# A change to a kernel

A Trainium2 kernel in raw Bass. Each change is traced through the code before it is run; then its result is given, and at the end why.

## The inputs

From the reference program:

~~~python
kernel_name = 'mk_audio_tower_d1_tok_audfeat512_r4_466a31'
~~~

The reference program's inputs, by name, type and shape:

~~~text
x: float32 [8, 750, 128]
L0_tok_W1: float32 [128, 512]
L0_tok_b1: float32 [512]
L0_tok_W2: float32 [512, 512]
L0_tok_b2: float32 [512]
L0_tok_W3: float32 [512, 1]
L0_tok_b3: float32 [1]
L0_attn_norm_w: float32 [1, 1, 128]
L0_attn_w_qkv: float32 [128, 1536]
L0_attn_mem_kv: float32 [2, 8, 64, 8]
L0_attn_w_out: float32 [512, 128]
L0_attn_b_out: float32 [128]
L0_attn_out_norm_w: float32 [1, 1, 128]
L0_ffn_switch_w: float32 [16, 128]
L0_ffn_switch_b: float32 [16]
L0_ffn_expert_w: float32 [16, 128, 128]
L0_ffn_expert_b: float32 [16, 128]
~~~

## The kernel

This version passes the check below. Parts that the changes do not touch are left out, as marked.

~~~python
from contextlib import ExitStack
import numpy as np
import concourse.bass as bass
from concourse import mybir
F32 = mybir.dt.float32
F32R = mybir.dt.float32r
BF16 = mybir.dt.bfloat16
U32 = mybir.dt.uint32
I32 = mybir.dt.int32
ALU = mybir.AluOpType
ACT = mybir.ActivationFunctionType
AX = mybir.AxisListType
class Counted:
    def __init__(self, sem, per):
        self.sem, self.per = sem, per
    def count(self, b, k):
        return b * self.per + k
def after(eng, counted, b, k):
    eng.wait_ge(counted.sem, counted.count(b, k))
def audio_tower(nc, x, W1, b1, W2, b2, W3, b3, norm_w, w_qkv, mem_kv, w_out, b_out, out_norm_w,
                switch_w, switch_b, expert_w, expert_b, out):
    B, T, C = x.shape
    H = W1.shape[1]
    G = T // 2
    TP = 125
    TJ, GJ = T // TP, G // TP
# ... lines 27 to 29 left out
    HEADS, D = mem_kv.shape[1], mem_kv.shape[2]
    NM = mem_kv.shape[3]
    HID = HEADS * D
    PAIRS = HID // 128
# ... lines 34 to 38 left out
    E = switch_w.shape[0]
    CAP = int(1.2 * B * G / E)
    SLOT_ROWS = B - 2
    N = SLOT_ROWS * G
    TS = 120
    ROOM = 2 * TS
# ... lines 45 to 47 left out
    LAST = B - 1
    PRIOR = B - 2
    RING = 6
    with ExitStack() as ctx:
        def sb(name, shape, dt=F32):
            return ctx.enter_context(nc.sbuf_tensor(name, shape, dt))
        def counted(name, per):
            return Counted(ctx.enter_context(nc.semaphore(name)), per)
        def sem(name):
            return ctx.enter_context(nc.semaphore(name))
# ... lines 58 to 60 left out
        psB = [ctx.enter_context(nc.psum_tensor(f"psB{i}", [128, 512], F32)) for i in range(2)]
        psC = [ctx.enter_context(nc.psum_tensor(f"psC{i}", [128, 512], F32)) for i in range(4)]
        ident = sb("ident", [128, 128])
        ones = sb("ones", [128, 128])
# ... lines 65 to 90 left out
        ebr = sb("ebr", [128, E, C])
# ... lines 92 to 109 left out
        A = sb("A", [TP, TJ, G])
# ... lines 111 to 115 left out
        xn = sb("xn", [TP, GJ, C])
# ... lines 117 to 127 left out
        rk = sb("rk", [128, PAIRS])
# ... lines 129 to 133 left out
        osq = sb("osq", [TP, GJ, C])
# ... lines 135 to 145 left out
        rm = sb("rm", [TP, GJ])
# ... lines 147 to 164 left out
        ya = h1[0:TS].rearrange("p k i t -> p (k i t)")[:, 0:E * C].rearrange("p (e c) -> p e c", e=E)
        yb = A[0:TS].rearrange("p j g -> p (j g)")[:, 0:E * C].rearrange("p (e c) -> p e c", e=E)
# ... lines 167 to 173 left out
        yg = [t.rearrange("p (j c) -> p j c", j=GJ) for t in homes]
        wide = (qT[:].rearrange("p j a t -> p (j a t)"), ek[:].rearrange("p a n -> p (a n)"),
                ewf[:].rearrange("p e c -> p (e c)"), ebr[:].rearrange("p e c -> p (e c)"))
        last_only = [t[:, i * G:(i + 1) * G] for t in wide for i in range(t.shape[1] // G)][0:E]
        ring = [t[:].rearrange("p j c -> p (j c)")[:, i * G:(i + 1) * G] for t in (xt_all, xs_all, dx_all) for i in range(2)]
        only = {PRIOR: [ring[e % RING] for e in range(E)], LAST: last_only}
        rmw = osq
        ohT = {PRIOR: neg_g[0:E, :], LAST: kT[0:E, 0, 0:G]}
        s_w1 = sem("s_w1"); s_b1 = sem("s_b1"); s_w2 = sem("s_w2"); s_w3 = sem("s_w3")
        s_wr = sem("s_wr")
        s_ident = sem("s_ident")
        s_const = sem("s_const")
        s_csel = sem("s_csel")
# ... lines 187 to 190 left out
        s_zero = sem("s_zero"); s_zfill = sem("s_zfill"); s_eb = sem("s_eb")
# ... lines 192 to 209 left out
        c_m = counted("c_m", 1); c_rk = counted("c_rk", 1); c_ms = counted("c_ms", 1)
        c_fin = counted("c_fin", 1); c_o = counted("c_o", 1); c_ss = counted("c_ss", 3); c_rs2 = counted("c_rs2", 1); c_ro = counted("c_ro", 2)
        c_on = counted("c_on", 3); c_h2 = counted("c_h2", 1)
        c_bn2 = counted("c_bn2", 3); c_mv2 = counted("c_mv2", 1); c_var2 = counted("c_var2", 1); c_rs3 = counted("c_rs3", 1); c_xf = counted("c_xf", 1)
        c_xft = counted("c_xft", 1); c_xfc = counted("c_xfc", 1); c_lg = counted("c_lg", 1); c_lb = counted("c_lb", 1)
        c_mx = counted("c_mx", 1); c_eq = counted("c_eq", 2); c_rm = counted("c_rm", 1); c_oh = counted("c_oh", 1)
        c_ls = counted("c_ls", 1); c_le = counted("c_le", 1); c_sume = counted("c_sume", 1); c_rp = counted("c_rp", 1)
        c_cnt = counted("c_cnt", 4); c_pos = counted("c_pos", 1); c_pp = counted("c_pp", 2)
# ... lines 218 to 229 stand in the diff
        def bank_lg(b):
            if row_is(b, PRIOR):
                return psA[1][:, G + 1:]
            return psC[3] if row_is(b, LAST) else psA[0]
        def bank_pos(b):
            return psA[1][:, G + 1 + GJ * E:] if row_is(b, PRIOR) else psC[1]
        def banks_dense(b):
            return (psC[0], psC[1], psC[3]) if row_is(b, LAST) else (psA[0], psB[0], psB[1])
        def bank_chosen(b):
            return psC[2] if row_is(b, LAST) else psA[1]
        def xf_turned(b):
            return W1f[:, 0:G] if row_is(b, LAST) else xfT[:]
        def row_is(b, row):
            return isinstance(b, int) and b == row
# ... lines 244 to 260 left out
        def before(b):
            return None if isinstance(b, int) and b == 0 else b - 1
# ... lines 263 to 276 left out
        def _(sp):
            def load_tokens(b, prev):
# ... lines 279 to 281 left out
                sp.dma_start(xt[:], x[bass.ds(b, 1)].rearrange("o (j p) c -> p (o j) c", p=TP)).then_inc(c_x.sem, 16)
# ... lines 283 to 289 left out
            sp.dma_start(W1f[:], W1).then_inc(s_w1, 16)
            load_tokens(0, None)
            sp.dma_start(b1c[:], b1.rearrange("(k p) -> p k", p=128), allow_slow_non_contiguous=True).then_inc(s_b1, 16)
            sp.dma_start(W2f, W2.rearrange("(k p) n -> p k n", p=128)).then_inc(s_w2, 16)
            for dst, src in ((b2r[:], b2.partition_broadcast(TP)), (W3r[:], W3.rearrange("h o -> (o h)").partition_broadcast(TP))):
                sp.dma_start(dst, src).then_inc(s_w3, 16)
            sp.wait_ge(s_zero, 1)
            load_next_tokens(0, None)
            for dst, src in ((b3r[:], b3.partition_broadcast(TP)),
# ... lines 299 to 306 left out
                sp.dma_start(dst, src, allow_slow_non_contiguous=True).then_inc(s_wr, 16)
            sp.wait_ge(s_zero, 2)
            for i in range(2):
                rows = SLOTS // 2
                sp.dma_start(slot_x[i * rows:(i + 1) * rows].rearrange("(p r) c -> p r c", p=TS), zero).then_inc(s_zfill, 16)
            load_tokens(1, 0)
            load_next_tokens(1, 0)
            sp.wait_ge(s_zfill, 32)
            sp.dma_start(ebr[:].rearrange("p e c -> p (e c)"),
                         expert_b.rearrange("e c -> (e c)").partition_broadcast(128)).then_inc(s_eb, 16)
# ... lines 317 to 319 left out
            after(sp, c_sct, SLOT_ROWS - 1, 48)
            after(sp, c_z, LAST, TJ)
            for i in range(2):
                part = slot_x[i * 8 * ROOM:(i + 1) * 8 * ROOM].rearrange("(e s) c -> s e c", s=ROOM)
                sp.dma_start(sx_a[:, 8 * i:8 * i + 8, :], part[0:TS]).then_inc(s_sx[i], 16)
# ... lines 325 to 333 stand in the diff
                sp.dma_start(out[b].rearrange("(j p) c -> p j c", p=TP), yg[b]).then_inc(s_out, 16)
            sp.wait_ge(s_out, 16 * B)
        @block.gpsimd
        def _(pool):
            pool.memset(ident[:], 0.0).then_inc(s_csel, 1)
            pool.wait_ge(s_csel, 1)
            pool.affine_select(out=ident[:], in_=ident[:], compare_op=ALU.not_equal, fill=1.0, base=0,
# ... lines 341 to 344 left out
            pool.memset(ebr[:], 0.0).then_inc(s_zero, 1)
            pool.memset(ones[:], 1.0).then_inc(s_csel, 1)
# ... lines 347 to 386 left out
            def norm2(b, prev):
                after(pool, c_ss, b, 3)
                if prev is not None:
                    after(pool, c_ro, prev, 1)
                pool.tensor_tensor(rs2[:, 0], ss[:], p_half, ALU.pow).then_inc(c_rs2.sem, 1)
            def norm3(b, prev):
                after(pool, c_var2, b, 1)
                if prev is not None:
                    after(pool, c_xf, prev, 1)
                pool.tensor_tensor(rs3[:, 1], rs3[:, 0], m_half, ALU.pow).then_inc(c_rs3.sem, 1)
            def counts(b, prev):
# ... lines 398 to 402 left out
                for j in range(GJ):
                    after(pool, c_cnt, b, j + 1)
                    pool.tensor_tensor(cnt[:, j + 1, :], cnt[:, j, :], oh[:, j, :], ALU.add).then_inc(c_cnt.sem, 1)
            def scatter(b, prev):
# ... lines 407 to 413 left out
                pool.tensor_scalar(place[:, 0], rm[:], -float(ROOM), float(SLOTS - 1), ALU.mult, ALU.add).then_inc(c_idx.sem, 1)
                after(pool, c_idx, b, 1)
                pool.tensor_tensor(place[:, 1], place[:, 0], pos[:], ALU.add).then_inc(c_idx.sem, 1)
# ... lines 417 to 421 left out
                pool.tensor_tensor(place[:, 4], place[:, 3], tok[:], ALU.add).then_inc(c_idx.sem, 1)
# ... lines 423 to 425 left out
                pool.tensor_scalar(tok[:], tok[:], float(G), None, ALU.add).then_inc(c_idx.sem, 1)
# ... lines 427 to 432 left out
            def step(m, f, k, r):
# ... lines 434 to 443 left out
                if k is not None:
                    norm3(k, before(k))
                    counts(k, before(k))
            def fetch(b):
                for j in range(GJ):
                    pool.indirect_dma_start(out=yg[b][:, j, :], out_offset=None, in_=slot_y,
# ... lines 450 to 468 stand in the diff
        def _(act):
            def copy(out_, in_):
                return nc.scalar.activation(out_, in_, ACT.Copy)
            def x_hi(b, prev, i):
# ... lines 473 to 475 left out
                copy(xTh[:, i, 0:HALF], psA[i][:, 0:HALF]).then_inc(c_xth.sem, 1)
            def gelu1(b, prev, i, k):
# ... lines 478 to 481 left out
                nc.scalar.activation(h1[:, k, i, :], psA[n % 2][:, 0:HP], ACT.Gelu, bias=b1c[:, k:k + 1]).then_inc(c_g1.sem, 1)
# ... lines 483 to 486 left out
            def take_h(b, prev):
# ... lines 488 to 491 left out
                copy(h[:].rearrange("p j c -> p (j c)"), bank_warp(b)[0:TP, 0:GJ * C]).then_inc(c_h.sem, 1)
            def xn_hi(b, prev):
# ... lines 494 to 496 left out
                copy(xh[:, 0:G], bank_xn(b)[:, 0:G]).then_inc(c_xh.sem, 1)
            def take_v(b, prev, j):
# ... lines 499 to 502 left out
                copy(v[0:n, j, :], bank_vq(b, j)[0:n, :]).then_inc(c_vc.sem, 1)
# ... lines 504 to 517 left out
            def take_kt(b, prev, j):
# ... lines 519 to 522 left out
                copy(kT[0:n, j, :], psC[j][0:n, :]).then_inc(c_kta.sem, 1)
            def take_qt(b, prev, j):
                after(act, c_qt, b, j + 1)
                if prev is not None:
                    after(act, c_fin, prev, 1)
                copy(qT[:, j, :, :].rearrange("p a t -> p (a t)"), psC[j][:, 0:PAIRS * TP]).then_inc(c_qtc.sem, 1)
            def take_ctx(b, prev):
                after(act, c_ctx, b, 1)
                if prev is not None:
                    after(act, c_m, prev, 1)
                copy(cbd[D:128, :, D:128], psC[0][D:128, :].rearrange("p (a d) -> p a d", a=PAIRS)[:, :, D:128]).then_inc(c_cba.sem, 1)
                if ends(b):
                    copy(cbd[0:D, :, 0:D], psC[0][0:D, :].rearrange("p (a d) -> p a d", a=PAIRS)[:, :, 0:D]).then_inc(c_cbd.sem, 1)
            def take_xft(b, prev):
# ... lines 537 to 539 left out
                copy(xf_turned(b), bank_xf(b)[:, 0:G]).then_inc(c_xfc.sem, 1)
            def setup():
                act.wait_ge(s_prept, 1)
                copy(mvT[:], psC[0][0:NM, 0:HID]).then_inc(s_prepc, 1)
                act.wait_ge(s_prept, 2)
                copy(swT[:], psC[1][:, 0:E]).then_inc(s_prepc, 1)
                for i in range(4):
                    act.wait_ge(s_prept, 3 + i)
                    copy(ewT[:, 4 * i:4 * i + 4, :], psC[2 + i % 2][:].rearrange("p (e f) -> p e f", e=4)).then_inc(s_prepc, 1)
# ... lines 549 to 554 left out
            def take_tokens(p):
                act.wait_ge(s_ext, p + 1)
                if p == 0:
                    after(act, c_h1l, LAST, 2)
# ... lines 559 to 573 stand in the diff
                    gelu1(m, before(m), 0, 1)
                if f is not None:
                    gelu2(f, 5)
# ... lines 577 to 626 left out
            def ending():
                f, k = LAST, PRIOR
                gelu2(f, 5)
                for j in range(KJ):
                    take_kt(k, before(k), j)
                take_ctx(k, before(k))
# ... lines 633 to 671 stand in the diff
                x_hi(0, None, i)
            act.wait_ge(s_b1, 16)
            pipeline(act, step, ending, setup)
        @block.tensor
        def _(pe):
            mm = nc.tensor.matmul
            def split(ps, wh, wl, mh, ml):
# ... lines 679 to 699 left out
            def layer2(b, prev, j):
# ... lines 701 to 708 left out
                ps = psB[j % 2][0:TP, :]
# ... lines 710 to 715 left out
            def sums(b, prev):
# ... lines 717 to 723 left out
                mm(psC[3][0:TP, 0:TJ + 1], ones[0:TP, 0:TP], pre[:], start=False, stop=True).then_inc(c_cs.sem, 1)
            def warp(b, prev):
# ... lines 726 to 736 left out
                last.then_inc(c_warp.sem, 1)
            def xn_transposed(b, prev):
# ... lines 739 to 746 left out
                last.then_inc(c_xnt.sem, 1)
            def values(b, prev, j):
# ... lines 749 to 762 left out
                ps = bank_vq(b, j)[0:cols.stop - cols.start, :]
                split(ps, xh[:, cols], xl[:, cols], Wqh[:, w], Wql[:, w]).then_inc(c_v.sem, 1)
            def queries(b, prev, j):
                after(pe, c_vc, b, j + 1)
                ps = bank_vq(b, j)[0:TP, :]
                cols, w = slice(j * TP, (j + 1) * TP), slice(0, HID)
                split(ps, xh[:, cols], xl[:, cols], Wqh[:, w], Wql[:, w]).then_inc(c_q.sem, 1)
            def keys(b, prev, p):
                if p >= 1:
                    after(pe, c_qs, b, p)
                else:
# ... lines 774 to 779 stand in the diff
                mm(bank[:, G:NK], ident[:], mkv[:, 0, p, :], start=True, stop=True).then_inc(c_k.sem, 1)
            def k_transposed(b, prev, j):
                after(pe, c_ke, b, 4)
                if j == 1 and prev is not None and not row_is(b, LAST):
                    after(pe, c_pp, prev, 1)
                n = KEYS[j].stop - KEYS[j].start
                for p in range(PAIRS):
                    last = nc.tensor.transpose(psC[j][0:n, p * 128:(p + 1) * 128], ek[:, p, KEYS[j]], ident[:])
                last.then_inc(c_kt.sem, 1)
            def q_transposed(b, prev, j):
                after(pe, c_qn, b, 1)
                after(pe, c_kta, b, j + 1)
                if ends(b) and j == 0:
                    after(pe, c_cba, b, 1)
                    after(pe, c_cbd, b, 1)
                for p in range(PAIRS):
                    last = nc.tensor.transpose(psC[j][:, p * TP:(p + 1) * TP], q[:, j, p * 128:(p + 1) * 128],
                                               ident[0:TP, 0:TP])
                last.then_inc(c_qt.sem, 1)
            def context(b, prev):
# ... lines 800 to 811 left out
            def fold(b, prev):
                after(pe, c_cba, b, 1)
                after(pe, c_cbd, b, 1)
                after(pe, c_qtc, b, 2)
                for p in range(PAIRS):
                    last = mm(psC[1][:, p * C:(p + 1) * C], cbd[:, p, :], wo[:, p, :], start=True, stop=True)
                last.then_inc(c_m.sem, 1)
            def attend(b, prev):
                after(pe, c_ms, b, 1)
                after(pe, c_qtc, b, 3)
                for j in range(GJ):
                    for p in range(PAIRS):
                        last = mm(psC[0][0:TP, j * C:(j + 1) * C], qT[:, j, p, :], m[:, p, :], start=p == 0, stop=p == PAIRS - 1)
                last.then_inc(c_fin.sem, 1)
            def xf_transposed(b, m):
                after(pe, c_xf, b, 1)
                if m is not None:
                    after(pe, c_g1, m, 8)
                if row_is(b, LAST):
                    after(pe, c_qtc, b, 3)
                if row_is(b, PRIOR):
                    after(pe, c_xl, LAST, 1)
                for j in range(GJ):
                    last = nc.tensor.transpose(bank_xf(b)[:, j * TP:(j + 1) * TP], xf[:, j, :], ident[0:TP, 0:TP])
                last.then_inc(c_xft.sem, 1)
            def logits(b, m):
                after(pe, c_xfc, b, 1)
                if m is not None:
                    after(pe, c_g1, m, 7)
                if row_is(b, LAST):
                    after(pe, c_ke, b, PAIRS)
                for j in range(GJ):
                    last = mm(bank_lg(b)[0:TP, j * E:(j + 1) * E], xf_turned(b)[:, j * TP:(j + 1) * TP], swT[:], start=True, stop=True)
                last.then_inc(c_lg.sem, 1)
# ... lines 846 to 852 stand in the diff
                mm(ps, ones_b[:], cnt[:, 0:GJ, :].rearrange("p j e -> p (j e)"), start=False, stop=True).then_inc(c_pos.sem, 1)
            def setup():
                pe.wait_ge(s_wr, 16 * N_WR)
                for p in range(PAIRS):
                    last = nc.tensor.transpose(psC[0][0:NM, p * 128:(p + 1) * 128], mkv[:, 1, p, :], ident[:])
                last.then_inc(s_prept, 1)
                nc.tensor.transpose(psC[1][:, 0:E], swf[:], ident[0:E, 0:E]).then_inc(s_prept, 1)
# ... lines 860 to 870 left out
            def expert_tokens(p):
                if p % 4 == 0:
                    pe.wait_ge(s_sx[p // 4], 32)
                if p == 0:
                    after(pe, c_h, LAST, 1)
                else:
                    pe.wait_ge(s_exc, p)
                for i in range(2):
                    nc.tensor.transpose(psA[0][:, i * ROOM:i * ROOM + TS], sx_a[:, 2 * p + i, :], ident[0:TS, 0:TS])
                    last = nc.tensor.transpose(psA[0][:, i * ROOM + TS:(i + 1) * ROOM], sx_b[:, 2 * p + i, :], ident[0:TS, 0:TS])
# ... lines 881 to 900 stand in the diff
                if b == PRIOR:
                    after(pe, c_xfc, b, 1)
                    after(pe, c_lb, b, 1)
                    after(pe, c_pp, b, 1)
                for j in range(GJ):
                    last = nc.tensor.transpose(bank_chosen(b)[:, j * TP:(j + 1) * TP], rmw[:, j, :], ident[0:TP, 0:TP])
                last.then_inc(s_rmt[b], 1)
# ... lines 908 to 915 stand in the diff
                    after(pe, c_lb, LAST, 1)
                pe.wait_ge(s_only[b], 1)
                for j in range(GJ):
                    mm(banks_dense(b)[j][0:TP, 0:C], ohT[b][:, j * TP:(j + 1) * TP], ebs[:], start=True, stop=False)
            def dense(b, e):
                pe.wait_ge(s_only[b], e + 2)
                for j in range(GJ):
                    last = mm(banks_dense(b)[j][0:TP, 0:C], only[b][e][:, j * TP:(j + 1) * TP], ewT[:, e, :], start=False, stop=e == E - 1)
                last.then_inc(s_dense[b], 1)
            def step(m, f, k, r):
# ... lines 926 to 961 left out
                if m is not None:
                    layer2(m, before(m), 3)
# ... lines 964 to 978 stand in the diff
                        keys(f, before(f), p)
# ... lines 980 to 986 stand in the diff
                for j in range(KJ):
                    k_transposed(k, before(k), j)
                sums(f, before(f))
                context(k, before(k))
                for j in range(GJ):
                    q_transposed(k, before(k), j)
# ... lines 993 to 1047 stand in the diff
            pe.wait_ge(s_const, 2)
            pe.wait_ge(s_prep, 2)
            pipeline(pe, step, ending, setup)
        @block.vector
        def _(dve):
# ... lines 1053 to 1068 left out
            def split_h1(b, prev, i):
# ... lines 1070 to 1074 left out
                vec.tensor_tensor(h1l[:, :, i, :], h1[:, :, i, :], h1h[:, :, i, :], ALU.subtract).then_inc(c_h1l.sem, 1)
            def bias2(b, prev, j):
# ... lines 1077 to 1081 left out
                vec.tensor_tensor(h2b[:, h2_slot(j), :], psB[j % 2][0:TP, :], b2r[:], ALU.add).then_inc(c_b2.sem, 1)
# ... lines 1083 to 1088 left out
            def minus_z(b, prev):
# ... lines 1090 to 1092 left out
                vec.tensor_scalar(sg[:, 0], z[:], b3r[:, 0:1], -1.0, ALU.add, ALU.mult).then_inc(c_nz.sem, 1)
            def scan(b, prev):
# ... lines 1095 to 1097 left out
                vec.tensor_scalar(sg[:, 2], sg[:, 1], 1.0, None, ALU.add).then_inc(c_s.sem, 1)
# ... lines 1099 to 1103 left out
                vec.tensor_tensor_scan(pre[:, 1:TJ + 1], ones[0:TP, 0:TJ], sx[:, 0:TJ], 0.0, ALU.mult, ALU.add).then_inc(c_scan.sem, 1)
            def lengths(b, prev):
                after(dve, c_cs, b, 1)
                vec.reciprocal(rt[:], psC[3][0:TP, TJ:TJ + 1]).then_inc(c_rt.sem, 1)
# ... lines 1108 to 1110 left out
                vec.tensor_scalar(cs[:], psC[3][0:TP, 0:TJ], rt[:, 0:1], float(G), ALU.mult, ALU.mult).then_inc(c_csn.sem, 1)
# ... lines 1112 to 1125 left out
            def moments1(b, prev):
# ... lines 1127 to 1137 left out
                vec.tensor_scalar(rs1[:, 0], mv1[:, :, 1], EPS, None, ALU.add).then_inc(c_var.sem, 1)
                vec.tensor_scalar(rs1[:, 1], mv1[:, :, 1], float(C), None, ALU.mult).then_inc(c_var.sem, 1)
            def normal1(b, prev):
# ... lines 1141 to 1157 left out
            def xn_lo(b, prev):
                after(dve, c_xh, b, 1)
                vec.tensor_tensor(xl[:, 0:G], bank_xn(b)[:, 0:G], xh[:, 0:G], ALU.subtract).then_inc(c_xl.sem, 1)
            def query_max(b, prev, j):
                after(dve, c_q, b, j + 1)
                ps = bank_vq(b, j)[0:TP, :].rearrange("p (h d) -> p h d", h=HEADS)
                vec.tensor_reduce(qm[:, j, :], ps, AX.X, ALU.max).then_inc(c_qm.sem, 1)
                after(dve, c_qm, b, j + 1)
                if prev is not None:
                    after(dve, c_qt, prev, 3)
                vec.tensor_tensor(q[:, j, :].rearrange("p (h d) -> p h d", h=HEADS), ps,
                                  qm[:, j, :].unsqueeze(2).to_broadcast([TP, HEADS, D]), ALU.subtract).then_inc(c_qs.sem, 1)
            def key_max(b, prev, p):
                after(dve, c_k, b, p + 1)
                if prev is not None:
                    after(dve, c_ke, prev, 4)
                vec.tensor_reduce(nkm[:, p:p + 1], bank_k(b, p)[:, 0:NK], AX.X, ALU.max, negate=True).then_inc(c_km.sem, 1)
# ... lines 1175 to 1186 left out
            def take_ctx(b, prev):
                after(dve, c_ctx, b, 1)
                if prev is not None:
                    after(dve, c_m, prev, 1)
                vec.tensor_copy(cbd[0:D, :, 0:D], psC[0][0:D, :].rearrange("p (a d) -> p a d", a=PAIRS)[:, :, 0:D]).then_inc(c_cbd.sem, 1)
# ... lines 1192 to 1196 left out
            def take_m(b, prev):
                after(dve, c_m, b, 1)
                after(dve, c_rk, b, 1)
                if prev is not None:
                    after(dve, c_fin, prev, 1)
                vec.tensor_tensor(m[:], psC[1][:].rearrange("p (a c) -> p a c", a=PAIRS),
                                  rk[:].unsqueeze(2).to_broadcast([128, PAIRS, C]), ALU.mult).then_inc(c_ms.sem, 1)
            def out_norm(b, prev):
# ... lines 1205 to 1207 left out
                vec.tensor_tensor(o[:], psC[0][0:TP, 0:GJ * C].rearrange("p (j c) -> p j c", j=GJ),
                                  bor[:].unsqueeze(1).to_broadcast([TP, GJ, C]), ALU.add).then_inc(c_o.sem, 1)
# ... lines 1210 to 1216 left out
            def residual(b, prev):
# ... lines 1218 to 1225 left out
                for j in range(GJ):
                    vec.scalar_tensor_tensor(osq[:, j, :], o[:, j, :], rs2[:, 2, j:j + 1], onr[:], ALU.mult, ALU.mult).then_inc(c_on.sem, 1)
# ... lines 1228 to 1231 left out
                vec.tensor_tensor(h2[:], hres[:], osq[:], ALU.add).then_inc(c_h2.sem, 1)
            def moments2(b, prev):
# ... lines 1234 to 1244 left out
                vec.tensor_scalar(rs3[:, 0], mv2[:, :, 1], EPS, None, ALU.add).then_inc(c_var2.sem, 1)
            def normal2(b, prev):
                after(dve, c_mv2, b, 1)
                after(dve, c_rs3, b, 1)
                if prev is not None:
                    after(dve, c_xft, prev, 1)
                    if prev < SLOT_ROWS:
                        after(dve, c_sct, prev, 48)
                    after(dve, c_base, prev, 3)
                for j in range(GJ):
                    last = vec.tensor_scalar(xf[:, j, :], h2[:, j, :], mv2[:, j, 0:1], rs3[:, 1, j:j + 1], ALU.subtract, ALU.mult)
                last.then_inc(c_xf.sem, 1)
            def take_logits(b, prev):
                after(dve, c_lg, b, 1)
                if prev is not None:
                    after(dve, c_ls, prev, 1)
                vec.tensor_tensor(lg[:], bank_lg(b)[0:TP, 0:GJ * E].rearrange("p (j e) -> p j e", j=GJ),
                                  swbr[:].unsqueeze(1).to_broadcast([TP, GJ, E]), ALU.add).then_inc(c_lb.sem, 1)
            def route(b, prev):
# ... lines 1264 to 1277 left out
                vec.tensor_reduce(rm[:], eq[:], AX.X, ALU.max).then_inc(c_rm.sem, 1)
# ... lines 1279 to 1282 left out
                vec.tensor_tensor(oh[:], rkb, rm[:].unsqueeze(2).to_broadcast([TP, GJ, E]), ALU.is_equal).then_inc(c_oh.sem, 1)
            def place_in_expert(b, prev):
                after(dve, c_pos, b, 1)
                vec.tensor_tensor(pp[:], bank_pos(b)[0:TP, 0:GJ * E].rearrange("p (j e) -> p j e", j=GJ), oh[:], ALU.mult).then_inc(c_pp.sem, 1)
# ... lines 1287 to 1289 left out
                vec.tensor_reduce(pos[:], pp[:], AX.X, ALU.add).then_inc(c_pp.sem, 1)
# ... lines 1291 to 1296 left out
            def probability(b, prev):
                after(dve, c_le, b, 1)
                vec.tensor_reduce(sume[:], le[:], AX.X, ALU.add).then_inc(c_sume.sem, 1)
                after(dve, c_sume, b, 1)
                vec.reciprocal(rp[:], sume[:]).then_inc(c_rp.sem, 1)
            def keep_base(b, prev):
# ... lines 1303 to 1309 left out
                for j in range(GJ):
                    vec.scalar_tensor_tensor(base[:, bass.ds(b * GJ + j, 1), :].rearrange("p o c -> p (o c)"), xf[:, j, :], nk[:, j:j + 1], h2[:, j, :],
                                             ALU.mult, ALU.add).then_inc(c_base.sem, 1)
            def x_lo_next(m):
# ... lines 1314 to 1319 stand in the diff
                vec.tensor_copy(rmw[:], rm[:].unsqueeze(2).to_broadcast([TP, GJ, C])).then_inc(s_rmw[b], 1)
            def own_experts(b):
                dve.wait_ge(s_rmt[b], 1)
                if b == LAST:
# ... lines 1324 to 1330 stand in the diff
                    after(dve, c_xt, LAST, 2)
                vec.tensor_scalar(ohT[b], bank_chosen(b)[0:E, 0:G], rank_e[:, 0:1], None, ALU.is_equal).then_inc(s_only[b], 1)
                after(dve, c_xfc, b, 1)
            def own_tokens(b, e):
                if b == PRIOR and e >= RING:
                    dve.wait_ge(s_dense[b], e - RING + 1)
                vec.scalar_tensor_tensor(only[b][e], bank_chosen(b)[:, 0:G], float(E - e), xf_turned(b), ALU.is_equal, ALU.mult).then_inc(s_only[b], 1)
            def finish_row(b):
# ... lines 1339 to 1350 left out
            def step(m, f, k, r):
# ... lines 1352 to 1390 left out
                if f is not None:
                    xn_lo(f, before(f))
                if k is not None:
                    residual(k, before(k))
                    moments2(k, before(k))
                if f is not None:
                    keep_h(f, before(f))
# ... lines 1398 to 1426 stand in the diff
                key_sum(k, r)
                dot3(f, k, 4)
                dot3(f, k, 5)
                minus_z(f, k)
                query_sum(k, r)
                scan(f, k)
                query_norm(k, r)
                lengths(f, k)
# ... lines 1435 to 1497 stand in the diff
            vec.tensor_tensor(W1l[:], W1f[:], W1h[:], ALU.subtract).then_inc(s_prep, 1)
            for i in range(2):
                x_lo(0, None, i)
# ... lines 1501 to 1526 left out
~~~

## The check

Each version is built for the chip and then run in the instruction-level simulator with its race detector on. The run must end, and the outputs must be finite and agree with the reference within bounds. A version can fail by a data race, a semaphore race, a deadlock, NaN or inf, wrong values, a read of memory that it has not written, or a refusal by the build. The simulator fills memory that was never written with NaN and refuses most reads of bytes that still belong to an earlier tile. The race detector takes semaphore waits and drains, with what follows from them, as order. Queue order serves between TensorE's matmuls and transposes, except in the row-tile case below; on another engine it does not order a compute instruction's write after an earlier compute instruction's read, whatever the distance. It also counts as data races, when nothing orders them, two engines on one PSUM bank and 32-partition quadrant, reads included; two matmuls from different row tiles of one tiling mode into one bank and quadrant; and two Pool instructions in which different Q7 cores both read or both write the same 16 partitions, the cores being counted from each operand's start partition. A wait on an engine's compute instruction covers its earlier compute instructions. Most reads of SBUF or PSUM bytes last written under another tensor's name are refused, padding included.

## Change 1, to the kernel above

~~~diff
--- before.py
+++ after.py
@@ -218,12 +218,12 @@
         c_keep = counted("c_keep", 1); c_idx = counted("c_idx", 9); c_sct = counted("c_sct", 48)
         c_ck = counted("c_ck", 2); c_base = counted("c_base", 3)
         s_sx = [sem(f"s_sx{i}") for i in range(2)]
-        s_ext = sem("s_ext"); s_exc = sem("s_exc"); s_ey = sem("s_ey"); s_ya = sem("s_ya"); s_yb = sem("s_yb")
+        s_ext = sem("s_ext"); s_exc = sem("s_exc"); s_ey = sem("s_ey"); s_eyb = sem("s_eyb")
         s_yst = sem("s_yst"); s_yg = [sem(f"s_yg{b}") for b in range(SLOT_ROWS)]
         s_res = sem("s_res"); s_out = sem("s_out")
         s_rmw = {b: sem(f"s_rmw{b}") for b in (PRIOR, LAST)}; s_rmt = {b: sem(f"s_rmt{b}") for b in (PRIOR, LAST)}
         s_only = {b: sem(f"s_only{b}") for b in (PRIOR, LAST)}; s_dense = {b: sem(f"s_dense{b}") for b in (PRIOR, LAST)}
-        ROW_ORDER = [0, PRIOR, 1, 2, 3, LAST, 4, 5]
+        ROW_ORDER = [0, 1, LAST, 2, PRIOR, 3, 4, 5]
         block = ctx.enter_context(nc.Block())
         def bank_xf(b):
             return psC[2] if row_is(b, LAST) else psA[1]
@@ -325,9 +325,8 @@
                 sp.dma_start(sx_b[:, 8 * i:8 * i + 8, :], part[TS:ROOM]).then_inc(s_sx[i], 16)
             for i in range(4):
                 part = slot_y[i * 4 * ROOM:(i + 1) * 4 * ROOM].rearrange("(e s) c -> s e c", s=ROOM)
-                sp.wait_ge(s_ya, 2 * (i + 1))
+                sp.wait_ge(s_eyb, 2 * (i + 1))
                 sp.dma_start(part[0:TS], ya[:, 4 * i:4 * i + 4, :]).then_inc(s_yst, 16)
-                sp.wait_ge(s_yb, 2 * (i + 1))
                 sp.dma_start(part[TS:ROOM], yb[:, 4 * i:4 * i + 4, :]).then_inc(s_yst, 16)
             for n, b in enumerate(ROW_ORDER):
                 sp.wait_ge(s_res, n + 1)
@@ -450,19 +449,21 @@
                                             in_offset=bass.IndirectOffsetOnAxis(ap=idx_g[:, b * GJ + j:b * GJ + j + 1], axis=0),
                                             bounds_check=SLOTS - 1, oob_is_err=True).then_inc(s_yg[b], 16)
             def ending():
+                scatter(PRIOR - 1, PRIOR - 2)
                 sigmoid_pow(LAST, PRIOR)
-                scatter(PRIOR - 1, PRIOR - 2)
                 norm1(LAST, PRIOR)
                 norm2(PRIOR, PRIOR - 1)
                 norm3(PRIOR, PRIOR - 1)
                 counts(PRIOR, PRIOR - 1)
-                norm2(LAST, PRIOR)
-                norm3(LAST, PRIOR)
                 after(pool, c_idx, SLOT_ROWS - 1, 9)
                 pool.wait_ge(s_yst, 128)
                 fetch(0)
+                norm2(LAST, PRIOR)
+                fetch(1)
+                norm3(LAST, PRIOR)
+                fetch(2)
                 counts(LAST, PRIOR)
-                for b in range(1, SLOT_ROWS):
+                for b in range(3, SLOT_ROWS):
                     fetch(b)
             pipeline(pool, step, ending, lambda: pool.wait_ge(s_const, N_CONST))
         @block.scalar
@@ -559,15 +560,14 @@
                 if p >= 2:
                     act.wait_ge(s_ey, p - 1)
                 copy(sxT[:, p % 2, :], psA[0][:, 0:2 * ROOM]).then_inc(s_exc, 1)
-            def take_outputs(p):
-                if p == 0:
-                    after(act, c_h1l, LAST, 2)
-                    after(act, c_warp, LAST, 1)
-                act.wait_ge(s_ey, p + 1)
-                pair = slice(2 * p, 2 * p + 2)
-                ps = psB[p % 2][0:TS, :].rearrange("p (e c) -> p e c", c=C)
-                copy(ya[:, pair, :], ps[:, 0:2, :]).then_inc(s_ya, 1)
-                copy(yb[:, pair, :], ps[:, 2:4, :]).then_inc(s_yb, 1)
+            def take_m(b, prev):
+                after(act, c_m, b, 1)
+                after(act, c_rk, b, 1)
+                if prev is not None:
+                    after(act, c_fin, prev, 1)
+                for p in range(PAIRS):
+                    last = nc.scalar.activation(m[:, p, :], psC[1][:, p * C:(p + 1) * C], ACT.Copy, scale=rk[:, p:p + 1])
+                last.then_inc(c_ms.sem, 1)
             def step(m, f, k, r):
                 if m is not None:
                     gelu1(m, before(m), 0, 0)
@@ -633,39 +633,32 @@
                 for j in range(GJ):
                     take_qt(k, before(k), j)
                 take_h(f, before(f))
+                take_m(k, before(k))
+                take_tokens(0)
                 xn_hi(f, before(f))
+                take_tokens(1)
                 for j in range(GJ):
                     take_v(f, before(f), j)
-                take_tokens(0)
+                take_tokens(2)
                 query_exp(f, 0)
-                take_outputs(0)
-                take_tokens(1)
+                take_tokens(3)
                 query_exp(f, 1)
-                take_outputs(1)
-                take_tokens(2)
+                take_tokens(4)
                 query_exp(f, 2)
                 key_exp(f, before(f), 0)
+                take_tokens(5)
                 key_exp(f, before(f), 1)
                 key_exp(f, before(f), 2)
+                take_tokens(6)
                 key_exp(f, before(f), 3)
-                take_outputs(2)
-                take_tokens(3)
                 for j in range(KJ):
                     take_kt(f, k, j)
-                take_outputs(3)
-                take_tokens(4)
+                take_tokens(7)
+                take_ctx(f, k)
+                for j in range(GJ):
+                    take_qt(f, k, j)
                 take_xft(k, before(k))
-                take_ctx(f, k)
-                take_outputs(4)
-                take_tokens(5)
                 route_exp(k, before(k))
-                for j in range(GJ):
-                    take_qt(f, k, j)
-                take_outputs(5)
-                take_tokens(6)
-                take_outputs(6)
-                take_tokens(7)
-                take_outputs(7)
                 take_xft(f, k)
                 route_exp(f, k)
             for i in range(2):
@@ -774,6 +767,8 @@
                     after(pe, c_xl, b, 1)
                 if row_is(b, LAST) and p == 0:
                     after(pe, c_o, b - 1, 1)
+                if row_is(b, PRIOR) and p == 0:
+                    after(pe, c_pp, b - 1, 1)
                 bank = bank_k(b, p)
                 w = slice(HID + p * 128, HID + (p + 1) * 128)
                 split(bank[:, 0:G + 1], Wqh[:, w], Wql[:, w], xh[:], xl[:])
@@ -846,7 +841,9 @@
             def positions(b, f):
                 after(pe, c_oh, b, 1)
                 after(pe, c_cnt, b, 4)
-                if f is not None:
+                if row_is(f, PRIOR):
+                    after(pe, c_xl, f, 1)
+                elif f is not None:
                     after(pe, c_ke, f, 1)
                 ps = bank_pos(b)[0:TP, 0:GJ * E]
                 mm(ps, tri_b[:], oh[:].rearrange("p j e -> p (j e)"), start=True, stop=False)
@@ -881,20 +878,15 @@
                 last.then_inc(s_ext, 1)
             def expert_products(p):
                 pe.wait_ge(s_exc, p + 1)
-                if p == 0:
-                    pe.wait_ge(s_eb, 16)
                 if p < 2:
                     after(pe, c_b2, LAST, TJ)
                 else:
-                    pe.wait_ge(s_ya, p - 1)
-                    pe.wait_ge(s_yb, p - 1)
+                    pe.wait_ge(s_eyb, p - 1)
                 ps, xT = psB[p % 2], sxT[:, p % 2, :]
-                bias = ebr[0:1, 2 * p:2 * p + 2, :].rearrange("p e c -> p (e c)").unsqueeze(1).to_broadcast([1, 2, 2 * C])
-                mm(ps[0:TS, :].rearrange("p (t n) -> p t n", t=2), ones[0:1, 0:TS], bias, start=True, stop=False)
                 for i in range(2):
                     w = ewT[:, 2 * p + i, :]
-                    mm(ps[0:TS, i * C:(i + 1) * C], xT[:, i * ROOM:i * ROOM + TS], w, start=False, stop=False)
-                    last = mm(ps[0:TS, (2 + i) * C:(3 + i) * C], xT[:, i * ROOM + TS:(i + 1) * ROOM], w, start=False, stop=i == 1)
+                    mm(ps[0:TS, i * C:(i + 1) * C], xT[:, i * ROOM:i * ROOM + TS], w, start=True, stop=True)
+                    last = mm(ps[0:TS, (2 + i) * C:(3 + i) * C], xT[:, i * ROOM + TS:(i + 1) * ROOM], w, start=True, stop=True)
                 last.then_inc(s_ey, 1)
             def chosen_on_rows(b):
                 pe.wait_ge(s_rmw[b], 1)
@@ -908,8 +900,7 @@
             def dense_bias(b):
                 if b == PRIOR:
                     pe.wait_ge(s_exc, E // 2)
-                    pe.wait_ge(s_ya, E // 2)
-                    pe.wait_ge(s_yb, E // 2)
+                    pe.wait_ge(s_eyb, E // 2)
                 else:
                     after(pe, c_o, LAST, 1)
                     after(pe, c_pp, LAST, 1)
@@ -964,15 +955,22 @@
                 if f is not None:
                     for j in range(GJ):
                         values(f, before(f), j)
+                if m == LAST:
+                    xf_transposed(k, m)
+                if f is not None:
                     for j in range(GJ):
                         queries(f, before(f), j)
+                if m == LAST:
+                    logits(k, m)
                 if m is not None:
                     layer2(m, before(m), 4)
-                if k is not None:
+                if m == LAST:
+                    positions(k, f)
+                if k is not None and m != LAST:
                     xf_transposed(k, m)
                 if f is not None:
                     keys(f, before(f), 0)
-                if k is not None:
+                if k is not None and m != LAST:
                     logits(k, m)
                 if f is not None:
                     for p in range(1, PAIRS):
@@ -980,7 +978,7 @@
                 if m is not None:
                     x_next(m, k)
                     layer2(m, before(m), 5)
-                if k is not None:
+                if k is not None and m != LAST:
                     positions(k, f)
             def ending():
                 f, k = LAST, PRIOR
@@ -993,55 +991,56 @@
                 warp(f, before(f))
                 fold(k, before(k))
                 attend(k, before(k))
+                expert_tokens(0)
                 xn_transposed(f, before(f))
+                expert_tokens(1)
+                expert_products(0)
                 for j in range(GJ):
                     values(f, before(f), j)
-                queries(f, before(f), 0)
-                expert_tokens(0)
-                queries(f, before(f), 1)
-                queries(f, before(f), 2)
+                expert_tokens(2)
+                for j in range(GJ):
+                    queries(f, before(f), j)
+                expert_products(1)
                 keys(f, before(f), 0)
-                expert_products(0)
-                expert_tokens(1)
+                expert_tokens(3)
+                expert_products(2)
                 keys(f, before(f), 1)
-                expert_products(1)
-                expert_tokens(2)
+                expert_tokens(4)
+                expert_products(3)
                 keys(f, before(f), 2)
+                expert_tokens(5)
+                expert_products(4)
                 keys(f, before(f), 3)
-                expert_products(2)
-                expert_tokens(3)
+                expert_tokens(6)
+                expert_products(5)
                 for j in range(KJ):
                     k_transposed(f, k, j)
-                expert_products(3)
-                expert_tokens(4)
+                expert_tokens(7)
+                expert_products(6)
+                context(f, k)
+                expert_products(7)
+                for j in range(GJ):
+                    q_transposed(f, k, j)
+                fold(f, k)
                 xf_transposed(k, None)
-                context(f, k)
-                expert_products(4)
-                expert_tokens(5)
+                attend(f, k)
                 logits(k, None)
-                for j in range(GJ):
-                    q_transposed(f, k, j)
-                expert_products(5)
-                expert_tokens(6)
-                fold(f, k)
                 positions(k, None)
-                expert_products(6)
-                expert_tokens(7)
-                expert_products(7)
-                attend(f, k)
                 chosen_on_rows(k)
                 dense_bias(k)
-                for e in range(9):
+                for e in range(6):
                     dense(k, e)
                 xf_transposed(f, None)
                 logits(f, None)
-                for e in range(9, E):
+                for e in range(6, 10):
                     dense(k, e)
                 chosen_on_rows(f)
                 positions(f, None)
                 dense_bias(f)
                 for e in range(E):
                     dense(f, e)
+                for e in range(10, E):
+                    dense(k, e)
             pe.wait_ge(s_ident, 1)
             for i in range(2):
                 x_transposed(0, None, i, None)
@@ -1314,6 +1313,16 @@
                 if has_next(m):
                     for i in range(2):
                         x_lo(m + 1, m, i)
+            def expert_bias(p):
+                if p == 0:
+                    dve.wait_ge(s_eb, 16)
+                    after(dve, c_h1l, LAST, 2)
+                    after(dve, c_warp, LAST, 1)
+                dve.wait_ge(s_ey, p + 1)
+                pair = slice(2 * p, 2 * p + 2)
+                ps = psB[p % 2][:].rearrange("p (e c) -> p e c", c=C)
+                vec.tensor_tensor(ya[:, pair, :], ps[0:TS, 0:2, :], ebr[0:TS, pair, :], ALU.add)
+                vec.tensor_tensor(yb[:, pair, :], ps[0:TS, 2:4, :], ebr[0:TS, pair, :], ALU.add).then_inc(s_eyb, 1)
             def spread_choice(b):
                 after(dve, c_rm, b, 1)
                 after(dve, c_h2, b, 1)
@@ -1324,7 +1333,7 @@
                     after(dve, c_fin, b, 1)
                     after(dve, c_ctx, b, 1)
                     dve.wait_ge(s_ext, E // 2)
-                    dve.wait_ge(s_ey, E // 2)
+                    dve.wait_ge(s_eyb, E // 2)
                 else:
                     after(dve, c_clip, LAST, 1)
                     after(dve, c_warp, LAST, 1)
@@ -1398,29 +1407,36 @@
                 if m is not None:
                     dot3(m, before(m), 2)
                     bias2(m, before(m), 3)
+                if m == LAST:
+                    normal2(k, before(k))
                 if f is not None:
                     query_max(f, before(f), 0)
-                if k is not None:
+                if k is not None and m != LAST:
                     normal2(k, before(k))
+                if m == LAST:
+                    take_logits(k, before(k))
+                    route(k, before(k))
                 if f is not None:
                     query_max(f, before(f), 1)
                     query_max(f, before(f), 2)
+                if m == LAST:
+                    place_in_expert(k, before(k))
                 if m is not None:
                     dot3(m, before(m), 3)
                 if f is not None:
                     key_max(f, before(f), 0)
-                if k is not None:
+                if k is not None and m != LAST:
                     take_logits(k, before(k))
                 if f is not None:
                     for p in range(1, PAIRS):
                         key_max(f, before(f), p)
-                if k is not None:
+                if k is not None and m != LAST:
                     route(k, before(k))
                 if m is not None:
                     x_lo_next(m)
                     bias2(m, before(m), 4)
                     bias2(m, before(m), 5)
-                if k is not None:
+                if k is not None and m != LAST:
                     place_in_expert(k, before(k))
             def ending():
                 f, k, r = LAST, PRIOR, PRIOR - 1
@@ -1435,63 +1451,69 @@
                 warp_weights(f, k)
                 probability(r, before(r))
                 keep_base(r, before(r))
-                take_m(k, r)
                 moments1(f, k)
+                normal1(f, k)
                 out_norm(k, r)
-                normal1(f, k)
+                xn_lo(f, k)
                 residual(k, r)
-                xn_lo(f, k)
-                moments2(k, r)
-                for j in range(GJ):
-                    query_max(f, k, j)
-                for p in range(PAIRS):
-                    key_max(f, k, p)
-                normal2(k, r)
                 keep_h(f, k)
+                expert_bias(0)
+                query_max(f, k, 0)
+                query_max(f, k, 1)
+                expert_bias(1)
+                query_max(f, k, 2)
+                expert_bias(2)
+                key_max(f, k, 0)
+                key_max(f, k, 1)
+                expert_bias(3)
+                key_max(f, k, 2)
+                key_max(f, k, 3)
+                expert_bias(4)
                 key_sum(f, k)
+                expert_bias(5)
                 query_sum(f, k)
                 query_norm(f, k)
+                expert_bias(6)
+                moments2(k, r)
+                expert_bias(7)
+                normal2(k, r)
+                take_m(f, k)
                 take_logits(k, r)
                 route(k, r)
                 spread_choice(k)
+                out_norm(f, k)
                 probability(k, r)
                 place_in_expert(k, r)
                 keep_base(k, r)
-                take_m(f, k)
-                own_experts(k)
-                for e in range(4):
-                    own_tokens(k, e)
-                out_norm(f, k)
-                own_tokens(k, 4)
-                own_tokens(k, 5)
                 residual(f, k)
                 moments2(f, k)
-                own_tokens(k, 6)
-                own_tokens(k, 7)
+                own_experts(k)
+                for e in range(3):
+                    own_tokens(k, e)
                 normal2(f, k)
-                for e in range(8, 13):
+                for e in range(3, 6):
                     own_tokens(k, e)
                 take_logits(f, k)
                 route(f, k)
                 spread_choice(f)
                 probability(f, k)
-                for e in range(13, E):
+                for e in range(6, 10):
                     own_tokens(k, e)
                 place_in_expert(f, k)
                 keep_base(f, k)
                 own_experts(f)
-                for e in range(8):
+                for e in range(E):
                     own_tokens(f, e)
+                for e in range(10, E):
+                    own_tokens(k, e)
                 finish_row(0)
-                for e in range(8, E):
-                    own_tokens(f, e)
+                finish_row(1)
+                finish_row(LAST)
+                finish_row(2)
                 finish_row(PRIOR)
-                finish_row(1)
-                finish_row(2)
                 finish_row(3)
-                finish_row(LAST)
-                for b in range(4, SLOT_ROWS):
-                    finish_row(b)
+                finish_row(4)
+                finish_row(5)
             dve.wait_ge(s_w1, 16)
             vec.tensor_copy(W1h[:], W1f[:]).then_inc(s_prep, 1)
             dve.wait_ge(s_prep, 1)
~~~

### Trace

1. Hunks in order.
 - Semaphores: `s_ya`, `s_yb` become `s_eyb`. `ROW_ORDER` is `[0,1,LAST,2,PRIOR,3,4,5]`.
 - SP: the `slot_y` stores wait on `s_eyb` only.
 - Pool ending: `scatter(PRIOR - 1)` goes first, and fetches interleave with `norm2/norm3/counts(LAST)`.
 - ACT: `take_outputs` goes out and `take_m` (psC[1], `rk`, `m`, `c_ms`) comes in. The ending is reordered.
 - PE: `keys(PRIOR,0)` waits `c_pp`; `positions` waits `c_xl` when f is PRIOR; `expert_products` loses its bias matmul; `dense_bias` waits `s_eyb`; the step for `m == LAST` and the ending are reordered.
 - DVE: `expert_bias` (psB, `ebr`, `ya`, `yb`) is added, `own_experts` waits `s_eyb`, and the step and ending are reordered.

2. Does the expert output path still have its order? `expert_bias(0)` waits `s_eb` 16, `c_h1l` and `c_warp` of LAST, then `s_ey` p+1. The DMA into `ebr` is a `partition_broadcast(128)`, so rows 0:TS are all written. Products p>=2 wait `s_eyb` p-1: p=2 waits 1 (psB[0] read at p=0), p=3 waits 2, p=7 waits 6. The uncounted `ya` write comes before the counted `yb` write, and a wait covers earlier instructions. SP waits 2, 4, 6, 8. Each operand pair has one PSUM input and one SBUF input, which the Trainium skill's PSUM page permits for VectorE. Sound.

3. The matmuls now have `start=True` on each 128-column group of one psB bank. Could the second clear spoil the first group? The PSUM page says `first_mm` clears the bits, not the data, and each group is a single matmul. Nothing accumulates later in the group.

4. `last_only` is cut from `qT`, `ek`, `ewf`, `ebr`, so late `own_tokens(LAST, e)` writes `ebr` after `expert_bias` read it on the same engine. Those writes follow `own_experts(LAST)`, which has `dve.wait_ge(s_eyb, E // 2)`, that is 8. Closed by that wait.

5. `take_m(PRIOR)` on ACT: it waits `c_m`, `c_rk` and `c_fin` of row 5. `attend` waits `c_ms` before it reads `m`. `c_ms` then gets its next increment from DVE `take_m(LAST)`, which waits `c_fin(PRIOR)`, itself behind PE's wait on `c_ms(PRIOR)`; the two incrementing engines are ordered. `key_sum(LAST)` rewriting `rk` depends on the LAST key exponentials, which ACT counts after `take_m`.

6. Expert interleave, deadlock? PE: tok0, xn, tok1, prod0, values, tok2, queries, prod1, keys0, tok3, prod2, keys1, tok4, prod3, keys2, tok5, prod4, keys3, tok6, prod5. First trip: `expert_products(0)` needs `s_exc` 1, from ACT right after `take_m`. Middle: prod4 needs `s_exc` 5 (ACT tok4, after `query_exp(f,1)`) and `s_eyb` 3 (bias2, after `query_max(f,2)`); both precede `key_max(f,3)`, so keys3 is reached. Last: prod7 needs `s_exc` 8 (ACT tok7 after `take_kt`) and `s_eyb` 6 (bias5, after `key_sum`). No cycle shows in printed lines.

7. Dense order: DVE `own_tokens(PRIOR, 6..9)` waits `s_dense` 1..4, and PE has `dense(k,0..5)` before. Trips 10..15 wait 5..10 and follow all LAST tokens; PE issues `dense(f,0..15)` and then `dense(k,10..15)`. psA[1] (chosen for PRIOR) is not a bank of the LAST steps issued after `chosen_on_rows(k)` (psC[0..3]), so it survives. Consistent.

8. The step for `m == LAST`: `logits(k)` now precedes `keys(f,0)`, and DVE `take_logits(k)` precedes `query_max(f,1)`. PE `logits` waits `c_xfc`, from ACT `take_xft(k)`. If ACT put that behind `query_exp(f,1)` there would be a cycle, but the ACT step is left out. Whether m can be a loop register in `m == LAST` is also not printed. Neither is guessed at. psC[1] itself is covered: `positions` waits `c_xl` of f, and `keys(PRIOR,0)` waits `c_pp`.

9. Ending of DVE around `osq`. The code has `rmw = osq`. `spread_choice(k)` writes `vec.tensor_copy(rmw[:], ...)` with `s_rmw[b]`. PE `chosen_on_rows(k)` reads `rmw[:, j, :]` and increments `s_rmt[k]`. The only printed DVE wait on that is the first line of `own_experts`: `dve.wait_ge(s_rmt[b], 1)`.

10. Before: spread_choice(k), probability, place_in_expert, keep_base, take_m(f), `own_experts(k)`, four tokens, out_norm(f), two tokens, `residual(f)`. The `s_rmt[PRIOR]` wait stood ahead of `residual(LAST)`.
 After: spread_choice(k), out_norm(f), probability(k), place_in_expert(k), keep_base(k), `residual(f)`, moments2(f), and only then `own_experts(k)`.
 `residual(LAST)` writes `vec.scalar_tensor_tensor(osq[:, j, :], o[:, j, :], ...)`. That overwrites the bytes PE is to transpose.

11. Does some other edge put `chosen_on_rows(PRIOR)` ahead of `residual(LAST)`? PE order there: attend(f), logits(k), positions(k), chosen_on_rows(k). `out_norm(f)` can wait for attend, and `place_in_expert(k)` waits `c_pos`; both stand before the chosen transposes. `residual` takes `rs2` from Pool `norm2(LAST)`, which follows `fetch(0)` and `c_ss`; these do not need the chosen transposes. Nor does an earlier PE completion imply a later one.

12. In the other direction, `chosen_on_rows(PRIOR)` also waits `after(pe, c_pp, b, 1)`, whose increment is in `place_in_expert(k)`, only a few DVE instructions before `residual(f)`. PE reads `osq` from that point on, while DVE goes on to `keep_base(k)` and then writes `osq`. A few lines of `residual` and `keep_base` are left out and were not changed; the old order did not need an `s_rmt` wait there. So the read by TensorE and the write by VectorE have no order in what is printed.

13. Values, if no detector stopped it: `out_norm(LAST)` may square into `osq` too (lines left out); then the transposes would take no ranks at all, and the selection for PRIOR would be wrong. The detector sees the unordered pair in any case.

14. Remaining: `finish_row` order 0, 1, LAST, 2, PRIOR, 3, 4, 5 equals `ROW_ORDER`. In the Pool ending, scatter waits are partly left out.

15. Weighing: the unordered `osq` pair holds on every schedule; the ACT step order is only a possible deadlock source. The forecast is a data race on `osq` (`rmw`) between `chosen_on_rows(PRIOR)` on TensorE and `residual(LAST)` on VectorE, with wrong values as its consequence.

Verdict before the run: it fails with a data race (chance of passing: 6 in 100).

### Result

The version failed with a data race.

~~~text
RaceCondition: Single-core race (core 0)
WRITE(osq) without proper synchronization with prior op READ(osq) which is PE instruction #1830, but this WRITE is only synchronized with PE instructions through #1829.
Prior Instruction I-3897 :  PE Matmult wait:S[c_pp]>=13 out=[dt.float32@psA1_set:[[512, 128], [1, 125]]] in=[dt.float32@ident_set:[[128, 125], [1, 125]], dt.float32@osq_set:[[384, 125], [1, 128]]] start_tensor_calc=True stop_tensor_calc=True is_transpose=True tile_size=(128, 128) tile_position=(0, 0) 
Current Instruction I-5850 : DVE TensorScalarPtr wait:S[c_ro]>=16 out=[dt.float32@osq_set:[[384, 125], [1, 128]]] in=[dt.float32@o_set:[[384, 125], [1, 128]], dt.float32@rs2_set+6:[[9, 125], [1, 1]], dt.float32@onr_set:[[128, 125], [1, 128]]] op0=AluOpType.mult reverse0=False op1=AluOpType.mult reverse1=False apply_transpose=False is_tensor_scalar_addr=False is_scalar_tensor_tensor=True is_tensor_tensor_scan=False negate_second_output=False  update:S[c_on]++1
~~~

## Trying a fix

Step 10 found it: PE #1830, a chosen transpose (`c_pp` >= 13), reads `osq`; the DVE write incrementing `c_on` is `residual(LAST)`, ordered through #1829 only. `own_experts(k)` must precede it, and also `out_norm(f, k)`, which likely squares into `osq`, as step 13 warned.

~~~diff
--- before.py
+++ after.py
@@ -1482,11 +1482,11 @@
                 route(k, r)
                 spread_choice(k)
-                out_norm(f, k)
                 probability(k, r)
                 place_in_expert(k, r)
                 keep_base(k, r)
+                own_experts(k)
+                out_norm(f, k)
                 residual(f, k)
                 moments2(f, k)
-                own_experts(k)
                 for e in range(3):
                     own_tokens(k, e)
~~~

The wait for `s_rmt[PRIOR]` now stands before all LAST functions that may write `osq`, so the ranks stay intact until the transposes end. PE reaches `chosen_on_rows(k)` without needing `out_norm(f, k)`: `take_m(f, k)` and `place_in_expert(k, r)` come first, so no cycle arises. The main remaining risk is a fault hidden by this one, most likely an earlier fetch into a left-out home or a left-out wait in `finish_row`. Chance of passing: 74 in 100.

The patched version passed the check.

The run confirms that the moved waits cure the race and that no second fault stops the simulated kernel; the version was not run on a chip. It gives up the issue of `out_norm(f, k)`, `residual(f, k)` and `moments2(f, k)` ahead of the rank transposes. Moving `out_norm` rests on left-out lines, and neither move was tested alone. A bare wait for `s_rmt[PRIOR]` after `keep_base(k, r)` was another place to mend the reported race; if `out_norm` does write `osq`, `out_norm(f, k)` would still have to move, for example behind that wait.

## Why change 1 failed

The check wants an order, by semaphore waits or drains, between one engine's read and another's later write of the same bytes; the overview page of the Trainium skill likewise calls unsynced access to the same memory a real hazard. Before the change, the `s_rmt` wait in `own_experts(k)` stood ahead of `residual(f, k)` and protected them. A chip could transpose overwritten values and choose wrong tokens for PRIOR; not run.

The trace in hindsight. The forecast was right. Steps 9 to 12 decided it: the alias, the moved `s_rmt` wait and the missing other edge. Step 15's "holds on every schedule" is right about the missing order; the wrong values that it adds depend on timing as far as the `residual` write goes. Step 13 rests on left-out lines of `out_norm`; if they do write `osq`, the loss does not depend on timing, because `out_norm(f, k)` stands between `spread_choice(k)` and `place_in_expert(k, r)`, whose `c_pp` the transposes wait for. The waits counted in steps 2, 6 and 7 agree with the code. Step 8 left the ACT order and the type of `m` open; the patched version passed with those parts unchanged, so neither stops this kernel. The left-out lines of `residual` in step 12 hold no covering wait, as the message shows.

To carry over. When a reorder moves a block that holds the only wait on another engine's read of a shared scratch buffer, list the writes to every alias of that buffer now issued before the wait.
